# A change to a kernel

A Trainium2 kernel in Tile for eight cores. Each change is traced through the code before it is run; then its result is given, and at the end why.

## The inputs

From the reference program:

~~~python
kernel_name = 'mk_seq_postln_d1_jaxref_r8_d94f27'
~~~

The reference program's inputs, by name, type and shape, before any split over the cores:

~~~text
L0_attn_hidden_states: bfloat16 [1, 1024, 512]
L0_attn_in_proj_w: bfloat16 [18560, 512]
L0_attn_conv_w: bfloat16 [10240, 1, 4]
L0_attn_conv_b: bfloat16 [10240]
L0_attn_dt_bias: bfloat16 [128]
L0_attn_A_log: bfloat16 [128]
L0_attn_D: bfloat16 [128]
L0_attn_norm_w: bfloat16 [8192]
L0_attn_out_proj_w: bfloat16 [512, 8192]
L0_ffn_weight: bfloat16 [512, 512]
L0_ffn_bias: bfloat16 [512]
~~~

## The kernel

This version passes the check below.

~~~python
import numpy as np
import concourse.bass as bass
import concourse.tile as tile
from concourse import mybir
BF = mybir.dt.bfloat16
F32 = mybir.dt.float32
I32 = mybir.dt.int32
ACT = mybir.ActivationFunctionType
OP = mybir.AluOpType
AX = mybir.AxisListType
ENG = mybir.EngineType
GROUPS = [list(range(8))]
ALL8 = ("core_a", "core_b", "hbm")
L = 1024
H = 512
NCH = 8
Q = 128
BLK = 256
NBLK = 4
HC = 16
HD = 64
CH = HC * HD
NX = 8
MAGIC = 1.5 * 2.0 ** 22
TIE = 2e-6
def input_shard_spec():
    return {
        "L0_attn_dt_bias": (ALL8,),
        "L0_attn_A_log": (ALL8,),
        "L0_attn_D": (ALL8,),
        "L0_attn_norm_w": (ALL8,),
        "L0_attn_out_proj_w": (None, ALL8),
        "L0_ffn_weight": (ALL8, None),
    }
def kernel(tc, ins, outs):
    nc = tc.nc
    pe, act, dve, pool, sp = nc.tensor, nc.scalar, nc.vector, nc.gpsimd, nc.sync
    hid = ins["L0_attn_hidden_states"]
    w_in = ins["L0_attn_in_proj_w"]
    conv_w = ins["L0_attn_conv_w"]
    conv_b = ins["L0_attn_conv_b"]
    out = outs[0]
    neg_scr = nc.dram_tensor("neg_scr", (128, 3, Q), BF)
    pos_scr = nc.dram_tensor("pos_scr", (128, 3, Q), BF)
    import contextlib
    from itertools import chain, islice
    with contextlib.ExitStack() as ex:
        cpool = ex.enter_context(tc.sbuf_pool(name="const", bufs=1))
        big = ex.enter_context(tc.sbuf_pool(name="big", bufs=1))
        work = ex.enter_context(tc.sbuf_pool(name="work", bufs=2))
        psa = ex.enter_context(tc.psum_pool(name="psa", bufs=4))
        psd = ex.enter_context(tc.psum_pool(name="psd", bufs=2))
        pss = ex.enter_context(tc.psum_pool(name="pss", bufs=2))
        ex.enter_context(tc.manual_schedule())
        onesb = cpool.tile([128, 512], BF, name="onesb")
        dve.memset(onesb[:], 1.0)
        hT = big.tile([128, 4, L], BF, name="hT")
        wbcT = big.tile([128, 4, 272], BF, name="wbcT")
        wxT = big.tile([128, 4, CH], BF, name="wxT")
        wgT = big.tile([128, 4, CH], BF, name="wgT")
        woT = big.tile([128, NX, H], BF, name="woT")
        wrow = cpool.tile([128, 2, H], BF, name="wrow")
        dtrow = cpool.tile([16, H], BF, name="dtrow")
        sp.dma_start_transpose(out=hT[:, :, 0:256], in_=hid[0, 0:256, :])
        pida = act.partition_id()
        act.dma_start(out=wrow[:], in_=w_in[16384:18432, :].rearrange("(g r p) f -> r p g f", g=2, r=8)
                      [bass.ds(pida, 1)].rearrange("o p g f -> (o p) g f"))
        act.dma_start(out=dtrow[:], in_=w_in[bass.ds(pida * 16 + 18432, 16), :])
        sp.dma_start_transpose(out=hT[:, :, 256:512], in_=hid[0, 256:512, :])
        sp.dma_start_transpose(out=hT[:, :, 512:1024], in_=hid[0, 512:1024, :])
        pid = sp.partition_id()
        for i in range(2):
            sp.dma_start_transpose(out=wxT[:, :, i * 512:(i + 1) * 512],
                                   in_=w_in[bass.ds(pid * 1024 + 8192 + i * 512, 512), :])
        for i in range(2):
            sp.dma_start_transpose(out=wgT[:, :, i * 512:(i + 1) * 512],
                                   in_=w_in[bass.ds(pid * 1024 + i * 512, 512), :])
        cwrow = cpool.tile([10, 128, 4], BF, name="cwrow")
        cbrow = cpool.tile([2, 128], BF, name="cbrow")
        nwrow = cpool.tile([8, 128], BF, name="nwrow")
        cb2 = cpool.tile([128, 512], BF, name="cb2")
        dve.memset(cb2[:], 0.0)
        hvec = cpool.tile([128, 3, HC], BF, name="hvec")
        cwf = conv_w[:, 0, :]
        act.dma_start(out=cwrow[0:2], in_=cwf[8192:10240, :].rearrange("(g r p) k -> r g p k", g=2, r=8)
                      [bass.ds(pida, 1)].rearrange("o g p k -> (o g) p k"))
        act.dma_start(out=cwrow[2:10], in_=cwf[bass.ds(pida * 1024, 1024), :].rearrange("(i p) k -> i p k", i=8))
        act.dma_start(out=cbrow[:], in_=conv_b[8192:10240].rearrange("(g r p) -> r g p", g=2, r=8)
                      [bass.ds(pida, 1)].rearrange("o g p -> (o g) p"))
        act.dma_start(out=hvec[:, 0, :], in_=ins["L0_attn_dt_bias"][:].partition_broadcast(128))
        act.dma_start(out=hvec[:, 1, :], in_=ins["L0_attn_A_log"][:].partition_broadcast(128))
        cbv = conv_b[bass.ds(pid * 1024, 1024)].rearrange("(i q d) -> q i d", q=2, d=64)
        for q in range(2):
            sp.dma_start(out=cb2[64 * q:64 * q + 1, :].rearrange("o (i d) -> o i d", d=64), in_=cbv[q:q + 1])
        sp.dma_start(out=hvec[:, 2, :], in_=ins["L0_attn_D"][:].partition_broadcast(128))
        sp.dma_start_transpose(out=woT[:], in_=ins["L0_attn_out_proj_w"][:, :])
        sp.dma_start(out=nwrow[:], in_=ins["L0_attn_norm_w"][:].rearrange("(i p) -> i p", i=8))
        wq_in = cpool.tile([128, 2, 128], BF, name="wq_in")
        fbias = cpool.tile([128, H], BF, name="fbias")
        hown = cpool.tile([48, H], BF, name="hown")
        hown2 = cpool.tile([64, H], BF, name="hown2")
        h8 = cpool.tile([128, H], BF, name="h8")
        sp.dma_start(out=wq_in[:], in_=ins["L0_ffn_weight"][:, :].rearrange("o (u g i) -> (o u) g i", u=2, g=2))
        warm = psd.tile([128, 512], F32, name="warm", tag="d")
        for i in range(9):
            pe.matmul(warm[:], lhsT=onesb[:, 0:128], rhs=onesb[:], start=True, stop=True)
        ident = cpool.tile([128, 128], BF, name="ident")
        identf = cpool.tile([128, 128], F32, name="identf")
        id64 = cpool.tile([128, 64], BF, name="id64")
        triu = cpool.tile([128, 128], F32, name="triu")
        ntriu = cpool.tile([128, 128], F32, name="ntriu")
        tril1 = cpool.tile([128, 128], F32, name="tril1")
        ones = cpool.tile([128, 128], F32, name="ones")
        xbc = big.tile([128, 2, 3 + L], BF, name="xbc")
        xpre = big.tile([128, NX, 3 + L], BF, name="xpre")
        dl = cpool.tile([115, 2, NCH, Q], BF, name="dl")
        dr = [cpool.tile([115, 2, HC, 64], BF, name=f"dr{i}") for i in range(2)]
        dve.memset(ones[:], 1.0)
        pool.affine_select(out=ident[:], in_=onesb[:, 0:128], compare_op=OP.is_equal, fill=0.0, base=0,
                           pattern=[[-1, 128]], channel_multiplier=1)
        pool.affine_select(out=triu[:], in_=ones[:], compare_op=OP.is_ge, fill=0.0, base=0,
                           pattern=[[1, 128]], channel_multiplier=-1)
        pool.affine_select(out=tril1[:], in_=ones[:], compare_op=OP.is_gt, fill=0.0, base=0,
                           pattern=[[-1, 128]], channel_multiplier=1)
        dve.memset(xbc[:, :, 0:3], 0.0)
        dve.memset(xpre[:, :, 0:3], 0.0)
        dve.memset(dr[0][0:112, 0], 0.0)
        dve.tensor_tensor(id64[:], ident[:, 0:64], ident[:, 64:128], op=OP.add)
        dve.tensor_copy(identf[:], ident[:])
        dve.tensor_scalar(ntriu[:], triu[:], -1.0, None, op0=OP.mult)
        dve.tensor_copy(dl[64:115].rearrange("p a c j -> p (a c) j"),
                        onesb[64:115, 0:128].unsqueeze(1).broadcast_to((51, 2 * NCH, Q)))
        for k in range(2):
            pool.affine_select(out=dl[0:64, k], in_=onesb[0:64, 0:128].unsqueeze(1).broadcast_to((64, NCH, Q)),
                               compare_op=OP.is_ge, fill=0.0,
                               base=-(1 + 64 * k), pattern=[[0, NCH], [1, Q]], channel_multiplier=-1)
        pool.affine_select(out=dr[0][0:64, 0], in_=dr[0][0:64, 0], compare_op=OP.not_equal, fill=-1e30, base=0,
                           pattern=[[0, HC], [1, 64]], channel_multiplier=-1)
        for k in range(3):
            pool.affine_select(out=dr[0][64:112, 0], in_=dr[0][64:112, 0], compare_op=OP.not_equal, fill=1.0,
                               base=16 * k, pattern=[[1, HC], [0, 64]], channel_multiplier=-1)
        pcw = cpool.tile([128, 4, 10], F32, name="pcw")
        pcb = cpool.tile([128, 2], F32, name="pcb")
        pnw = cpool.tile([128, 8], F32, name="pnw")
        diagb = big.tile([128, 2, 4, 128], BF, name="diagb")
        diagx = big.tile([128, NX, 4, 64], BF, name="diagx")
        def make_diagx(i, eng):
            for k in range(4):
                eng.tensor_scalar(diagx[:, i, k, :], id64[:], pcw[:, k, 2 + i:3 + i], None, op0=OP.mult)
        bcT = big.tile([128, 2, L], BF, name="bcT")
        def proj_bc(b):
            ps = psa.tile([128, 2, BLK], F32, name="pre", tag="a")
            for u in range(2):
                for k in range(4):
                    pe.matmul(ps[:, u, :], lhsT=wbcT[:, k, u * 128:u * 128 + 128], rhs=hT[:, k, b * BLK:b * BLK + BLK],
                              start=(k == 0), stop=(k == 3))
            dve.tensor_copy(xbc[:, :, 3 + b * BLK:3 + b * BLK + BLK], ps[:])
        def conv_bc(u, hf):
            t0 = hf * 512
            ps = psa.tile([128, 512], F32, name="cbc", tag="a")
            for k in range(4):
                pe.matmul(ps[:], lhsT=diagb[:, u, k, :], rhs=xbc[:, u, t0 + k:t0 + k + 512],
                          start=(k == 0), stop=(k == 3))
            act.activation(bcT[:, u, t0:t0 + 512], ps[:], ACT.Silu, bias=pcb[:, u:u + 1])
        def params_T():
            pp = pss.tile([128, 4, 10], BF, name="pp", tag="s")
            for k in range(4):
                pe.transpose(pp[:, k, :], cwrow[:, :, k], ident[0:10, 0:10])
            dve.tensor_copy(pcw[:], pp[:])
            for i in range(2):
                for k in range(4):
                    dve.tensor_scalar(diagb[:, i, k, :], ident[:], pcw[:, k, i:i + 1], None, op0=OP.mult)
            pb_ = pss.tile([128, 2], BF, name="ppb", tag="s")
            pe.transpose(pb_[:], cbrow[:], ident[0:2, 0:2])
            dve.tensor_copy(pcb[:], pb_[:])
        for u in range(2):
            pw = psa.tile([128, 4, 128], BF, name="pw", tag="a")
            for k in range(4):
                pe.transpose(pw[:, k, :], wrow[:, u, k * 128:k * 128 + 128], ident[:])
            if u == 0:
                dve.tensor_copy(wbcT[:, :, 0:128], pw[:])
            else:
                act.activation(wbcT[:, :, 128:256], pw[:], ACT.Copy)
        pw = pss.tile([128, 4, 16], BF, name="pwd", tag="s")
        for k in range(4):
            pe.transpose(pw[:, k, :], dtrow[:, k * 128:k * 128 + 128], ident[0:16, 0:16])
        act.activation(wbcT[:, :, 256:272], pw[:], ACT.Copy)
        proj_bc(0)
        proj_bc(1)
        params_T()
        proj_bc(2)
        proj_bc(3)
        for i in range(4, 8):
            make_diagx(i, pool)
        dtp = psd.tile([128, NCH, HC], F32, name="dtp", tag="d")
        for c in range(NCH):
            for k in range(4):
                pe.matmul(dtp[:, c, :], lhsT=hT[:, k, c * Q:(c + 1) * Q], rhs=wbcT[:, k, 256:272],
                          start=(k == 0), stop=(k == 3))
        dtv = cpool.tile([128, NCH, HC], F32, name="dtv")
        dve.tensor_tensor(dtv[:], dtp[:], hvec[:, 0, :].unsqueeze(1).broadcast_to((128, NCH, HC)), op=OP.add)
        dt = cpool.tile([128, NCH, HC], F32, name="dt")
        aexp = cpool.tile([128, HC], F32, name="aexp")
        act.activation(aexp[:], hvec[:, 1, :], ACT.Exp)
        act.activation(dt[:], dtv[:], ACT.Softplus)
        ldt = cpool.tile([128, NCH, HC], F32, name="ldt")
        dve.tensor_scalar(ldt[:], dt[:], 2.0 ** -100, 2.0 ** 40, op0=OP.max, op1=OP.mult)
        act.activation(ldt[:], ldt[:], ACT.Ln)
        adt = cpool.tile([128, NCH, HC], F32, name="adt")
        dve.scalar_tensor_tensor(adt[:], dt[:], -1.0, aexp[:].unsqueeze(1).broadcast_to((128, NCH, HC)),
                                 op0=OP.mult, op1=OP.mult)
        adt2 = adt[:].rearrange("p c h -> p (c h)")
        for i in range(4):
            make_diagx(i, dve)
        for u, hf in ((0, 0), (1, 0)):
            conv_bc(u, hf)
        spl = cpool.tile([128, 2, 3, Q], BF, name="spl")
        edec = cpool.tile([128, 3, NCH, HC], F32, name="edec")
        ecum, etot = edec[:, 0], edec[:, 2]
        xsc = cpool.tile([128, NCH, HC], F32, name="xsc")
        def load_cum(c):
            for k in range(2):
                sp.dma_start(out=dr[c % 2][112:115, k],
                             in_=pos_scr[c * 16:c * 16 + 16, :, k * 64:k * 64 + 64].rearrange("h s i -> s h i"))
        def decays():
            cpt = psd.tile([128, 2, 128], F32, name="cpt", tag="d")
            pe.matmul(cpt[:, 0, :], lhsT=adt2, rhs=ntriu[:], start=True, stop=False)
            pe.matmul(cpt[:, 0, :], lhsT=ldt[:].rearrange("p c h -> p (c h)"), rhs=identf[:], start=False, stop=True)
            pe.matmul(cpt[:, 1, :], lhsT=adt2, rhs=triu[:], start=True, stop=True)
            cps = psd.tile([128, 3, 128], F32, name="cps", tag="d")
            pe.matmul(cps[:, 0, :], lhsT=triu[:], rhs=adt2, start=True, stop=True)
            pe.matmul(cps[:, 1, :], lhsT=tril1[:], rhs=adt2, start=True, stop=True)
            pe.matmul(cps[:, 2, :], lhsT=ones[:], rhs=adt2, start=True, stop=True)
            r1 = cpool.tile([128, 2, Q], F32, name="r1")
            r2 = cpool.tile([128, 2, Q], F32, name="r2")
            dve.tensor_scalar(r1[:, 0, :], cpt[:, 0, :], -40.0 * float(np.log(2.0)), None, op0=OP.add)
            dve.tensor_copy(r1[:, 1, :], cpt[:, 1, :])
            dve.tensor_copy(spl[:, :, 0, :], r1[:])
            dve.tensor_tensor(r2[:], r1[:], spl[:, :, 0, :], op=OP.subtract)
            dve.tensor_copy(spl[:, :, 1, :], r2[:])
            dve.tensor_tensor(r2[:], r2[:], spl[:, :, 1, :], op=OP.subtract)
            dve.tensor_copy(spl[:, :, 2, :], r2[:])
            sp.dma_start(out=neg_scr[:, :, :], in_=spl[:, 0])
            sp.dma_start(out=pos_scr[:, :, :], in_=spl[:, 1])
            for k in range(2):
                for s in range(3):
                    sp.dma_start(out=dl[64 + s * 16:80 + s * 16, k, :, :],
                                 in_=neg_scr[:, s, :].rearrange("(c h) j -> h c j", h=HC))
                if k == 0:
                    load_cum(0)
            load_cum(1)
            dve.tensor_copy(dr[0][0:112, 1], dr[0][0:112, 0])
            dve.tensor_copy(dr[1][0:112, 0], dr[0][0:112, 0])
            dve.tensor_copy(dr[1][0:112, 1], dr[0][0:112, 0])
            return cps
        def edecays(cps):
            act.activation(edec[:].rearrange("p a c h -> p a (c h)"), cps[:], ACT.Exp)
            dve.tensor_tensor(xsc[:], dt[:], edec[:, 1], op=OP.mult)
        xtok = [None] * NCH
        sgate = [None] * NCH
        def a_proj(b):
            t0 = b * BLK
            for g in range(4):
                ps = psa.tile([128, 2, BLK], F32, name="pre", tag="a")
                for u in range(2):
                    i = 2 * g + u
                    for k in range(4):
                        pe.matmul(ps[:, u, :], lhsT=wxT[:, k, i * 128:(i + 1) * 128], rhs=hT[:, k, t0:t0 + BLK],
                                  start=(k == 0), stop=(k == 3))
                dve.tensor_copy(xpre[:, 2 * g:2 * g + 2, 3 + t0:3 + t0 + BLK], ps[:])
                yield 2048
        def a_conv(c):
            xtok[c] = work.tile([128, CH], BF, name="xtok", bufs=4)
            xv = xtok[c][:].rearrange("p (i q d) -> p q i d", q=2, d=64)
            ps = [psa.tile([128, NX, 64], F32, name=f"cx{q}", tag="a") for q in range(2)]
            for q in range(2):
                r = slice(64 * q, 64 * q + 64)
                pe.matmul(ps[q][:], lhsT=onesb[r, 0:128], rhs=cb2[r, :], start=True, stop=False)
            for i in range(NX):
                if i == 4:
                    yield 1300
                for k in range(4):
                    for q in range(2):
                        r = slice(64 * q, 64 * q + 64)
                        pe.matmul(ps[q][:, i, :], lhsT=xpre[r, i, c * Q + k:c * Q + k + Q], rhs=diagx[r, i, k, :],
                                  start=False, stop=(k == 3 and i == NX - 1))
            for q in range(2):
                act.activation(xv[:, q], ps[q][:], ACT.Silu)
            if c > 1:
                make_xd(c)
                make_dx(c)
            yield 2600
        def a_gate(c):
            sgate[c] = work.tile([128, CH], BF, name="sgate", bufs=4)
            for hf in range(2):
                ps = psa.tile([128, 512], F32, name="gt", tag="a")
                for k in range(4):
                    pe.matmul(ps[:], lhsT=hT[:, k, c * Q:c * Q + Q], rhs=wgT[:, k, hf * 512:hf * 512 + 512],
                              start=(k == 0), stop=(k == 3))
                act.activation(sgate[c][:, hf * 512:hf * 512 + 512], ps[:], ACT.Silu)
                yield 2048
        def a_second(b):
            yield from a_conv(2 * b)
            yield from a_conv(2 * b + 1)
            yield from a_gate(2 * b)
            yield from a_gate(2 * b + 1)
        S = big.tile([128, CH], F32, name="S")
        Sb = [big.tile([128, CH], BF, name=f"Sb{i}") for i in range(2)]
        xattn = cpool.tile([48, H], F32, name="xattn")
        xlast = cpool.tile([80, H], F32, name="xlast")
        gmask = cpool.tile([128, NCH, Q], BF, name="gmask")
        btok = cpool.tile([128, NCH, Q], BF, name="btok")
        expd = [None] * NCH
        mt = [None] * NCH
        xdt = [None] * NCH
        dxt = [None] * NCH
        yt = [None] * NCH
        rstd = [None] * NCH
        def heads(ap):
            return ap.rearrange("p (h d) -> p h d", d=HD)
        def bc(v):
            return v.unsqueeze(2).broadcast_to((v.shape[0], v.shape[1], HD))
        def g_and_btok(hf):
            ps = pss.tile([128, 4, Q], F32, name="gp", tag="s")
            pb = pss.tile([128, 4, Q], BF, name="bt", tag="s")
            for u in range(4):
                c = 4 * hf + u
                ts_ = slice(c * Q, c * Q + Q)
                pe.matmul(ps[:, u, :], lhsT=bcT[:, 0, ts_], rhs=bcT[:, 1, ts_], start=True, stop=True)
                pe.transpose(pb[:, u, :], bcT[:, 0, ts_], ident[:])
            dve.tensor_copy(gmask[:, 4 * hf:4 * hf + 4, :], ps[:])
            dve.tensor_copy(btok[:, 4 * hf:4 * hf + 4, :], pb[:])
        def diffs(c):
            le = work.tile([128, HC, Q], BF, name="lexp", bufs=3)
            expd[c] = le
            d = dr[c % 2]
            for k in range(2):
                for hh in range(2):
                    ps = psd.tile([128, 8, 64], F32, name="dif", tag="d")
                    pe.matmul(ps[:], lhsT=dl[:, k, c, :], rhs=d[:, k, hh * 8:hh * 8 + 8, :], start=True, stop=True)
                    act.activation(le[:, hh * 8:hh * 8 + 8, k * 64:k * 64 + 64], ps[:], ACT.Exp)
                    yield 512
            if c + 2 < NCH:
                load_cum(c + 2)
        def make_m(c):
            mt[c] = work.tile([128, HC, Q], BF, name="m")
            dve.tensor_tensor(mt[c][:], expd[c][:], gmask[:, c, :].unsqueeze(1).broadcast_to((128, HC, Q)), op=OP.mult)
        def make_xd(c):
            if c < NCH - 1:
                xdt[c] = work.tile([128, CH], BF, name="xd")
                pool.tensor_tensor(heads(xdt[c][:]), heads(xtok[c][:]), bc(xsc[:, c, :]), op=OP.mult)
        def make_dx(c):
            dxt[c] = work.tile([128, CH], BF, name="dx")
            pool.tensor_tensor(heads(dxt[c][:]), heads(xtok[c][:]), bc(hvec[:, 2, :]), op=OP.mult)
        yps = [None] * NCH
        parts = [None] * NCH
        def transp(c):
            yp = psa.tile([128, NX, 128], BF, name="yp", tag="a")
            for i in range(NX):
                pe.transpose(yp[:, i, :], yt[c][:, i * 128:i * 128 + 128], ident[:])
            yT = work.tile([128, NX, 128], BF, name="yT")
            act.activation(yT[:], yp[:], ACT.Copy)
            yps[c] = yT
        def outproj(c):
            run(outproj_parts(c))
        def outproj_parts(c):
            op = psa.tile([128, H], F32, name="op", tag="a")
            for i in range(NX):
                if i == NX // 2:
                    yield
                pe.matmul(op[:], lhsT=yps[c][:, i, :], rhs=woT[:, i, :], start=(i == 0), stop=(i == NX - 1))
            parts[c] = work.tile([128, H], F32, name="part", bufs=4)
            if c < NCH - 1:
                act.activation(parts[c][:], op[:], ACT.Copy, scale=rstd[c][:])
            else:
                dve.scalar_tensor_tensor(parts[c][:], op[:], rstd[c][:], h8[:], op0=OP.mult, op1=OP.add)
            yield
        def exchange(c):
            part = parts[c]
            dst = xattn[16 * c:16 * c + 16, :] if c < 3 else xlast[16 * c - 48:16 * c - 32, :]
            with tc.collective(replica_groups=GROUPS, shared_outs=[dst], shared_ins=[part[:]], sems=1) as cc:
                inc = cc.remote_dma_broadcast_einops(dst, part[:], remote_sem=cc.sems[0],
                                                     reduce="R (S t) f -> S t f", op=OP.add)
                cc.wait_inc(cc.sems[0], inc, acquire=[dst], acquire_for_writing=[part[:]])
        def state(c):
            for hf in range(2):
                hs = slice(hf * 512, hf * 512 + 512)
                st = pss.tile([128, 512], F32, name="st", tag="s")
                pe.matmul(st[:], lhsT=btok[:, c, :], rhs=xdt[c][:, hs], start=True, stop=True)
                if c > 0:
                    dve.tensor_tensor(S[:, hs], S[:, hs], st[:], op=OP.add)
                else:
                    dve.tensor_copy(S[:, hs], st[:])
        def state_out(c):
            act.activation(Sb[c % 2][:], S[:], ACT.Copy)
            if c + 1 < NCH - 1:
                pool.tensor_tensor(heads(S[:]), heads(S[:]), bc(etot[:, c + 1, :]), op=OP.mult)
        def y_off(c):
            t1 = work.tile([128, CH], BF, name="t1")
            for hf in range(2):
                hs = slice(hf * 512, hf * 512 + 512)
                yo = pss.tile([128, 512], F32, name="yo", tag="s")
                pe.matmul(yo[:], lhsT=bcT[:, 1, c * Q:c * Q + Q], rhs=Sb[(c - 1) % 2][:, hs], start=True, stop=True)
                dve.tensor_tensor(heads(t1[:, hs]), heads(yo[:]), bc(ecum[:, c, hf * 8:hf * 8 + 8]), op=OP.mult)
            return t1
        def y_diag(c, hf, t1, dx_on_pe):
            hs = slice(hf * 512, hf * 512 + 512)
            yd = pss.tile([128, 512], F32, name="yd", tag="s")
            if dx_on_pe:
                pe.matmul(yd[:], lhsT=ident[:], rhs=dxt[c][:, hs], start=True, stop=False)
            for h in range(8):
                hh = hf * 8 + h
                pe.matmul(yd[:, h * 64:h * 64 + 64], lhsT=mt[c][:, hh, :], rhs=xtok[c][:, hh * 64:hh * 64 + 64],
                          start=not dx_on_pe, stop=(h == 7) if dx_on_pe else True)
            y = yt[c]
            if t1 is None:
                dve.tensor_tensor(y[:, hs], yd[:], sgate[c][:, hs], op=OP.mult)
            else:
                dve.tensor_tensor(y[:, hs], yd[:], t1[:, hs], op=OP.add)
        def y_gate(c, hs):
            dve.tensor_tensor(yt[c][:, hs], yt[c][:, hs], sgate[c][:, hs], op=OP.mult)
        def y_square(c):
            ss = work.tile([128, 1], F32, name="ss")
            sq = work.tile([128, CH], BF, name="sq", bufs=1)
            act.activation(sq[:], yt[c][:], ACT.Square, accum_out=ss[:])
            rstd[c] = rsqrt(ss[:], 1.0 / CH, "rg", work)
        ALLC = slice(0, CH)
        def slot(c):
            yt[c] = work.tile([128, CH], BF, name="y")
            if c > 0:
                state(c)
            yield
            t1 = None
            if c > 0:
                t1 = y_off(c)
                yield
            state_out(c)
            if c > 0:
                if c % 2 == 1:
                    make_m(c + 1)
                transp(c - 1)
                yield
                dve.tensor_tensor(t1[:], t1[:], dxt[c][:], op=OP.add)
            for hf in range(2):
                y_diag(c, hf, t1, c == 0)
                yield
            if c > 0:
                y_gate(c, ALLC)
                outproj(c - 1)
                if c % 2 == 0:
                    exchange(c - 1)
                yield
            if c % 2 == 1:
                y_square(c)
        def last_slots():
            c = NCH - 2
            yt[c] = work.tile([128, CH], BF, name="y")
            yt[c + 1] = work.tile([128, CH], BF, name="y")
            gate = a_gate(c + 1)
            state(c)
            state_out(c)
            next(gate)
            t1 = y_off(c)
            next(gate)
            transp(c - 1)
            y_diag(c, 0, t1, True)
            y_diag(c, 1, t1, True)
            y_gate(c, ALLC)
            t1 = y_off(c + 1)
            op5 = outproj_parts(c - 1)
            next(op5)
            transp(c)
            y_diag(c + 1, 0, t1, True)
            y_diag(c + 1, 1, t1, True)
            next(op5)
            exchange(c - 1)
            y_square(c)
            y_gate(c + 1, slice(0, 512))
            y_gate(c + 1, slice(512, CH))
            op6 = outproj_parts(c)
            next(op6)
            c += 1
            yp = psa.tile([128, NX, 128], BF, name="yp", tag="a")
            yT = work.tile([128, NX, 128], BF, name="yT")
            for hf in range(2):
                for i in range(4 * hf, 4 * hf + 4):
                    pe.transpose(yp[:, i, :], yt[c][:, i * 128:i * 128 + 128], ident[:])
                dve.tensor_copy(yT[:, 4 * hf:4 * hf + 4, :], yp[:, 4 * hf:4 * hf + 4, :])
            yps[c] = yT
            next(op6)
            exchange(c - 1)
            y_square(c)
            outproj(c)
            exchange(c)
            warm = psd.tile([128, 512], F32, name="warm", tag="d")
            for i in range(33):
                pe.matmul(warm[:], lhsT=onesb[:, 0:128], rhs=onesb[:], start=True, stop=True)
        def run(gen):
            for _ in gen:
                pass
        def weave(g1, g2, n):
            g1, g2 = iter(g1), iter(g2)
            live = True
            while live:
                live = False
                for _ in range(n):
                    if next(g1, None) is not None:
                        live = True
                        yield 1
                if next(g2, None) is not None:
                    live = True
                    yield 1
        def braid(main, fill, late, n, side=None):
            fl = iter(fill)
            for _ in range(n):
                next(fl, None)
            for _ in main:
                for _ in range(n):
                    next(fl, None)
                    if side is not None:
                        next(side, None)
            for _ in fl:
                if side is not None:
                    next(side, None)
            for g in late:
                run(g)
        def spaced(g):
            for v in g:
                yield v
                yield 0
                yield 0
        def to_grid(v, shape, nm, pl):
            e = pl.tile(shape, I32, name=nm + "e")
            m = pl.tile(shape, F32, name=nm + "m")
            dve.tensor_scalar(e[:], v.bitcast(I32), 0x7F800000, None, op0=OP.bitwise_and)
            dve.tensor_scalar(m[:], e[:].bitcast(F32), 1.0, MAGIC, op0=OP.max, op1=OP.mult)
            t = pl.tile(shape, F32, name=nm + "t")
            dve.tensor_tensor(t[:], v, m[:], op=OP.add)
            dve.tensor_tensor(t[:], t[:], m[:], op=OP.subtract)
            return t
        mhalf = cpool.tile([128, 1], F32, name="mhalf")
        pool.memset(mhalf[:], -0.5)
        def rsqrt(v, scale, nm, pl):
            n = v.shape[0]
            a = pl.tile([n, 1], F32, name=nm + "a")
            r = pl.tile([n, 1], F32, name=nm + "r")
            pool.tensor_scalar(a[:], v, scale, 1e-5, op0=OP.mult, op1=OP.add)
            pool.tensor_tensor(r[:], a[:], mhalf[0:n, :], op=OP.pow)
            return r
        wqT_own = cpool.tile([128, 4, 64], BF, name="wqT_own")
        wqt = cpool.tile([128, 2, 128], BF, name="wqt")
        wqT = cpool.tile([128, 4, 8, 64], BF, name="wqT")
        def prep_ffn_weight():
            wamax = cpool.tile([128, 2], F32, name="wamax")
            dve.tensor_reduce(wamax[:], wq_in[:], AX.X, OP.max, apply_absolute_value=True)
            wscale = cpool.tile([128, 2], F32, name="wscale")
            yield
            dve.tensor_scalar(wscale[:], wamax[:], 1.0 / 6.0, None, op0=OP.mult)
            winv = cpool.tile([128, 2], F32, name="winv")
            dve.reciprocal(winv[:], wscale[:])
            wv = cpool.tile([128, 2, 128], F32, name="wv")
            for g in range(2):
                dve.tensor_scalar(wv[:, g, :], wq_in[:, g, :], winv[:, g:g + 1], TIE, op0=OP.mult, op1=OP.subtract)
            yield
            wg = to_grid(wv[:], [128, 2, 128], "wg", cpool)
            yield
            for g in range(2):
                dve.tensor_scalar(wqt[:, g, :], wg[:, g, :], wscale[:, g:g + 1], None, op0=OP.mult)
            yield
        def pass_ffn_weight():
            wqp = psa.tile([128, 2, 128], BF, name="wqp", tag="a")
            for g in range(2):
                pe.transpose(wqp[:, g, :], wqt[:, g, :], ident[:])
            for g in range(2):
                dve.tensor_copy(wqT_own[:].rearrange("p (u g) o -> p g u o", g=2)[:, g],
                                wqp[:, g, :].rearrange("p (o u) -> p u o", u=2))
            gather_ffn_weight()
        def gather_ffn_weight():
            with tc.collective(replica_groups=GROUPS, shared_outs=[wqT[:]], sems=1) as cc:
                inc = cc.remote_dma_broadcast_einops(wqT[:], wqT_own[:], remote_sem=cc.sems[0],
                                                     repeat="R p k o -> S p k R o")
                cc.wait_inc(cc.sems[0], inc, acquire=[wqT[:]])
        def fold_norm():
            pn = psa.tile([128, 8], BF, name="ppn", tag="a")
            pe.transpose(pn[:], nwrow[:], ident[0:8, 0:8])
            dve.tensor_copy(pnw[:], pn[:])
            for i in range(NX):
                dve.tensor_scalar(woT[:, i, :], woT[:, i, :], pnw[:, i:i + 1], None, op0=OP.mult)
        def layer_stats(src, n, nm):
            st = cpool.tile([n, 6], F32, name=nm + "s")
            mv = cpool.tile([n, 2], F32, name=nm + "v")
            dve.bn_stats(st[:], src)
            dve.bn_aggr(mv[:], st[:])
            return mv, rsqrt(mv[:, 1:2], 1.0, nm, cpool)
        fbuf = cpool.tile([80, 4, H], F32, name="fbuf")
        def ffn(x0, n, nm, result):
            if nm == "p":
                dve.tensor_tensor(x0, x0, hown[:], op=OP.add)
                yield
            bufs = [fbuf[0:n, k, :] for k in range(4)]
            mv, rs = layer_stats(x0, n, nm + "l")
            yield
            d = bufs[0]
            am = cpool.tile([n, 5], F32, name=nm + "am")
            dve.tensor_scalar(d, x0, mv[:, 0:1], None, op0=OP.subtract)
            dve.tensor_reduce(am[:, 0:1], d, AX.X, OP.max, apply_absolute_value=True)
            yield
            dve.reciprocal(am[:, 1:2], am[:, 0:1])
            dve.tensor_scalar(am[:, 4:5], rs[:], 2.0, None, op0=OP.mult)
            dve.tensor_scalar(am[:, 2:3], am[:, 1:2], 6.0, am[:, 4:5], op0=OP.mult, op1=OP.max)
            v = bufs[1]
            dve.tensor_scalar(v, d, am[:, 2:3], TIE, op0=OP.mult, op1=OP.subtract)
            yield
            e, m = bufs[2], bufs[3]
            dve.tensor_scalar(e.bitcast(I32), v.bitcast(I32), 0x7F800000, None, op0=OP.bitwise_and)
            dve.tensor_scalar(m, e, 1.0, MAGIC, op0=OP.max, op1=OP.mult)
            yield
            dve.tensor_tensor(v, v, m, op=OP.add)
            yield
            xq = cpool.tile([n, H], BF, name=nm + "q")
            dve.tensor_tensor(xq[:], v, m, op=OP.subtract)
            yield
            dve.tensor_scalar(am[:, 3:4], am[:, 0:1], rs[:], 3.0, op0=OP.mult, op1=OP.min)
            dve.tensor_scalar(am[:, 3:4], am[:, 3:4], 1.0 / 6.0, None, op0=OP.mult)
            dve.scalar_tensor_tensor(d, d, rs[:], fbias[0:n, :], op0=OP.mult, op1=OP.add)
            yield
            qp = psa.tile([128, 4, n], BF, name="qp", tag="a")
            for i in range(4):
                pe.transpose(qp[:, i, :], xq[:, i * 128:i * 128 + 128], ident[0:n, 0:n])
            qT = cpool.tile([128, 4, n], BF, name=nm + "qT")
            dve.tensor_scalar(qT[:], qp[:], 6.0, -6.0, op0=OP.min, op1=OP.max)
            yield
            fp = psa.tile([n, H], F32, name="fp", tag="a")
            for i in range(4):
                pe.matmul(fp[:], lhsT=qT[:, i, :], rhs=wqT[:, i].rearrange("p r o -> p (r o)"),
                          start=(i == 0), stop=(i == 3))
            dve.scalar_tensor_tensor(d, fp[:], am[:, 3:4], d, op0=OP.mult, op1=OP.add)
            mv, rs = layer_stats(d, n, nm + "k")
            yield
            mine = cpool.tile([n, H], BF, name=nm + "o")
            dve.tensor_scalar(mine[:], d, mv[:, 0:1], rs[:], op0=OP.subtract, op1=OP.mult)
            result.append(mine)
        def gather(every, mine):
            with tc.collective(replica_groups=GROUPS, shared_outs=[every], sems=1) as cc:
                inc = cc.remote_dma_broadcast_einops(every, mine[:], remote_sem=cc.sems[0],
                                                     repeat="R p f -> S p R f")
                cc.wait_inc(cc.sems[0], inc, acquire=[every])
        first = []
        first_pass = ffn(xattn[:], 48, "p", first)
        conv_bc(0, 1)
        cps = decays()
        conv_bc(1, 1)
        edecays(cps)
        run(a_proj(0))
        run(a_gate(0))
        run(a_gate(1))
        fold_norm()
        run(a_conv(0))
        make_xd(0)
        make_dx(0)
        run(a_conv(1))
        make_xd(1)
        make_dx(1)
        diff0 = diffs(0)
        g_and_btok(0)
        next(diff0)
        next(diff0)
        g_and_btok(1)
        proj1 = a_proj(1)
        next(proj1)
        state(0)
        run(weave(diff0, proj1, 1))
        make_m(0)
        sides = {1: prep_ffn_weight(), 4: chain([0] * 5, islice(first_pass, 8)), 5: spaced(first_pass)}
        for c in range(NCH - 2):
            b = c // 2 + 1
            fill = []
            if c % 2 == 0 and b < NBLK:
                ds = [diffs(c + 1), diffs(c + 2)] + ([diffs(c + 3)] if c == 4 else [])
                pieces = a_proj(b) if c > 0 else iter(())
                fill = chain([next(pieces, 0)], weave((v for g in ds for v in g), pieces, 2))
            elif b < NBLK:
                gs = [a_conv(2 * b), a_conv(2 * b + 1), a_gate(2 * b)]
                fill = (v for g in gs for v in g)
            late = [a_gate(c + 1)] if c in (2, 4) else []
            braid(slot(c), fill, [], 2 if c % 2 == 0 else 1, sides.get(c))
            if c % 2 == 0:
                y_square(c)
            for g in late:
                run(g)
            if c == 0:
                sp.dma_start(out=fbias[:], in_=ins["L0_ffn_bias"][:].partition_broadcast(128))
                sp.dma_start(out=h8[:], in_=hid[0, 896:1024, :])
                for u in range(7):
                    t = hown[16 * u:16 * u + 16, :] if u < 3 else hown2[16 * u - 48:16 * u - 32, :]
                    sp.dma_start(out=t, in_=hid[0, bass.ds(pid * 16 + 128 * u, 16), :])
            if c in (1, 4):
                run(sides[c])
            if c == 1:
                pass_ffn_weight()
            if c == 2:
                act.activation(h8[:], h8[:], ACT.Copy, scale=0.125)
            if c % 2 == 0:
                make_m(c + 1)
            if c == 4:
                mt[7] = expd[7]
                pool.tensor_tensor(mt[7][:], expd[7][:], gmask[:, 7, :].unsqueeze(1).broadcast_to((128, HC, Q)),
                                   op=OP.mult)
            if c % 2 == 1:
                exchange(c - 1)
        every1 = xpre[0:48, :, 0:512]
        every2 = wxT[0:80].rearrange("p k (a f) -> p (k a) f", a=2)
        ov = out[0].rearrange("(c r t) f -> c t r f", c=NCH, r=8)
        run(sides[5])
        gather(every1, first[0])
        for c in range(3):
            sp.dma_start(out=ov[c], in_=every1[16 * c:16 * c + 16])
        last_slots()
        dve.tensor_tensor(xlast[0:64, :], xlast[0:64, :], hown2[:], op=OP.add)
        second = []
        run(ffn(xlast[:], 80, "r", second))
        gather(every2, second[0])
        for c in range(5):
            (sp if c % 2 == 0 else act).dma_start(out=ov[3 + c], in_=every2[16 * c:16 * c + 16])
~~~

## The check

Each version is built for the chip and then run in the instruction-level simulator with its race detector on. The run must end, and the outputs must be finite and agree with the reference within bounds. A version can fail by a data race, a semaphore race, a deadlock, NaN or inf, wrong values, a read of memory that it has not written, or a refusal by the build. The simulator fills memory that was never written with NaN and refuses most reads of bytes that still belong to an earlier tile. Tile gives a tile its slot at its first write; tiles of one tag take their slots in the order in which the code first writes them, while other ready work may be reordered; a deadlock over slots is found when the kernel is built.

## Change 1, to the kernel above

~~~diff
--- before.py
+++ after.py
@@ -43,7 +43,7 @@
     neg_scr = nc.dram_tensor("neg_scr", (128, 3, Q), BF)
     pos_scr = nc.dram_tensor("pos_scr", (128, 3, Q), BF)
     import contextlib
-    from itertools import chain, islice
+    from itertools import chain
     with contextlib.ExitStack() as ex:
         cpool = ex.enter_context(tc.sbuf_pool(name="const", bufs=1))
         big = ex.enter_context(tc.sbuf_pool(name="big", bufs=1))
@@ -97,8 +97,8 @@
         sp.dma_start(out=nwrow[:], in_=ins["L0_attn_norm_w"][:].rearrange("(i p) -> i p", i=8))
         wq_in = cpool.tile([128, 2, 128], BF, name="wq_in")
         fbias = cpool.tile([128, H], BF, name="fbias")
-        hown = cpool.tile([48, H], BF, name="hown")
-        hown2 = cpool.tile([64, H], BF, name="hown2")
+        hown = cpool.tile([64, H], BF, name="hown")
+        hown2 = cpool.tile([48, H], BF, name="hown2")
         h8 = cpool.tile([128, H], BF, name="h8")
         sp.dma_start(out=wq_in[:], in_=ins["L0_ffn_weight"][:, :].rearrange("o (u g i) -> (o u) g i", u=2, g=2))
         warm = psd.tile([128, 512], F32, name="warm", tag="d")
@@ -306,8 +306,8 @@
             yield from a_gate(2 * b + 1)
         S = big.tile([128, CH], F32, name="S")
         Sb = [big.tile([128, CH], BF, name=f"Sb{i}") for i in range(2)]
-        xattn = cpool.tile([48, H], F32, name="xattn")
-        xlast = cpool.tile([80, H], F32, name="xlast")
+        xattn = cpool.tile([64, H], F32, name="xattn")
+        xlast = cpool.tile([64, H], F32, name="xlast")
         gmask = cpool.tile([128, NCH, Q], BF, name="gmask")
         btok = cpool.tile([128, NCH, Q], BF, name="btok")
         expd = [None] * NCH
@@ -377,7 +377,7 @@
             yield
         def exchange(c):
             part = parts[c]
-            dst = xattn[16 * c:16 * c + 16, :] if c < 3 else xlast[16 * c - 48:16 * c - 32, :]
+            dst = xattn[16 * c:16 * c + 16, :] if c < 4 else xlast[16 * c - 64:16 * c - 48, :]
             with tc.collective(replica_groups=GROUPS, shared_outs=[dst], shared_ins=[part[:]], sems=1) as cc:
                 inc = cc.remote_dma_broadcast_einops(dst, part[:], remote_sem=cc.sems[0],
                                                      reduce="R (S t) f -> S t f", op=OP.add)
@@ -466,6 +466,7 @@
             y_diag(c, 0, t1, True)
             y_diag(c, 1, t1, True)
             y_gate(c, ALLC)
+            y_square(c)
             t1 = y_off(c + 1)
             op5 = outproj_parts(c - 1)
             next(op5)
@@ -474,9 +475,9 @@
             y_diag(c + 1, 1, t1, True)
             next(op5)
             exchange(c - 1)
-            y_square(c)
             y_gate(c + 1, slice(0, 512))
             y_gate(c + 1, slice(512, CH))
+            y_square(c + 1)
             op6 = outproj_parts(c)
             next(op6)
             c += 1
@@ -489,11 +490,12 @@
             yps[c] = yT
             next(op6)
             exchange(c - 1)
-            y_square(c)
             outproj(c)
             exchange(c)
+            root = work.tile([1, 1], F32, name="root")
+            act.activation(root[:], ones[0:1, 0:1], ACT.Sqrt)
             warm = psd.tile([128, 512], F32, name="warm", tag="d")
-            for i in range(33):
+            for i in range(34):
                 pe.matmul(warm[:], lhsT=onesb[:, 0:128], rhs=onesb[:], start=True, stop=True)
         def run(gen):
             for _ in gen:
@@ -524,11 +526,6 @@
                     next(side, None)
             for g in late:
                 run(g)
-        def spaced(g):
-            for v in g:
-                yield v
-                yield 0
-                yield 0
         def to_grid(v, shape, nm, pl):
             e = pl.tile(shape, I32, name=nm + "e")
             m = pl.tile(shape, F32, name=nm + "m")
@@ -540,6 +537,8 @@
             return t
         mhalf = cpool.tile([128, 1], F32, name="mhalf")
         pool.memset(mhalf[:], -0.5)
+        eps = cpool.tile([128, 1], F32, name="eps")
+        pool.memset(eps[:], 1e-5)
         def rsqrt(v, scale, nm, pl):
             n = v.shape[0]
             a = pl.tile([n, 1], F32, name=nm + "a")
@@ -586,13 +585,18 @@
             dve.tensor_copy(pnw[:], pn[:])
             for i in range(NX):
                 dve.tensor_scalar(woT[:, i, :], woT[:, i, :], pnw[:, i:i + 1], None, op0=OP.mult)
-        def layer_stats(src, n, nm):
+        def layer_stats(src, n, nm, root=False):
             st = cpool.tile([n, 6], F32, name=nm + "s")
             mv = cpool.tile([n, 2], F32, name=nm + "v")
             dve.bn_stats(st[:], src)
             dve.bn_aggr(mv[:], st[:])
+            if root:
+                r = cpool.tile([n, 1], F32, name=nm + "r")
+                act.activation(r[:], mv[:, 1:2], ACT.Sqrt, bias=eps[0:n, :])
+                dve.reciprocal(r[:], r[:])
+                return mv, r
             return mv, rsqrt(mv[:, 1:2], 1.0, nm, cpool)
-        fbuf = cpool.tile([80, 4, H], F32, name="fbuf")
+        fbuf = cpool.tile([64, 4, H], F32, name="fbuf")
         def ffn(x0, n, nm, result):
             if nm == "p":
                 dve.tensor_tensor(x0, x0, hown[:], op=OP.add)
@@ -610,6 +614,9 @@
             dve.tensor_scalar(am[:, 2:3], am[:, 1:2], 6.0, am[:, 4:5], op0=OP.mult, op1=OP.max)
             v = bufs[1]
             dve.tensor_scalar(v, d, am[:, 2:3], TIE, op0=OP.mult, op1=OP.subtract)
+            pool.tensor_scalar(am[:, 3:4], am[:, 0:1], rs[:], 3.0, op0=OP.mult, op1=OP.min)
+            pool.tensor_scalar(am[:, 3:4], am[:, 3:4], 1.0 / 6.0, None, op0=OP.mult)
+            pool.scalar_tensor_tensor(d, d, rs[:], fbias[0:n, :], op0=OP.mult, op1=OP.add)
             yield
             e, m = bufs[2], bufs[3]
             dve.tensor_scalar(e.bitcast(I32), v.bitcast(I32), 0x7F800000, None, op0=OP.bitwise_and)
@@ -619,10 +626,6 @@
             yield
             xq = cpool.tile([n, H], BF, name=nm + "q")
             dve.tensor_tensor(xq[:], v, m, op=OP.subtract)
-            yield
-            dve.tensor_scalar(am[:, 3:4], am[:, 0:1], rs[:], 3.0, op0=OP.mult, op1=OP.min)
-            dve.tensor_scalar(am[:, 3:4], am[:, 3:4], 1.0 / 6.0, None, op0=OP.mult)
-            dve.scalar_tensor_tensor(d, d, rs[:], fbias[0:n, :], op0=OP.mult, op1=OP.add)
             yield
             qp = psa.tile([128, 4, n], BF, name="qp", tag="a")
             for i in range(4):
@@ -635,7 +638,7 @@
                 pe.matmul(fp[:], lhsT=qT[:, i, :], rhs=wqT[:, i].rearrange("p r o -> p (r o)"),
                           start=(i == 0), stop=(i == 3))
             dve.scalar_tensor_tensor(d, fp[:], am[:, 3:4], d, op0=OP.mult, op1=OP.add)
-            mv, rs = layer_stats(d, n, nm + "k")
+            mv, rs = layer_stats(d, n, nm + "k", nm == "r")
             yield
             mine = cpool.tile([n, H], BF, name=nm + "o")
             dve.tensor_scalar(mine[:], d, mv[:, 0:1], rs[:], op0=OP.subtract, op1=OP.mult)
@@ -646,7 +649,7 @@
                                                      repeat="R p f -> S p R f")
                 cc.wait_inc(cc.sems[0], inc, acquire=[every])
         first = []
-        first_pass = ffn(xattn[:], 48, "p", first)
+        first_pass = ffn(xattn[:], 64, "p", first)
         conv_bc(0, 1)
         cps = decays()
         conv_bc(1, 1)
@@ -671,7 +674,7 @@
         state(0)
         run(weave(diff0, proj1, 1))
         make_m(0)
-        sides = {1: prep_ffn_weight(), 4: chain([0] * 5, islice(first_pass, 8)), 5: spaced(first_pass)}
+        sides = {1: prep_ffn_weight(), 5: chain([0] * 2, first_pass)}
         for c in range(NCH - 2):
             b = c // 2 + 1
             fill = []
@@ -692,11 +695,10 @@
                 sp.dma_start(out=fbias[:], in_=ins["L0_ffn_bias"][:].partition_broadcast(128))
                 sp.dma_start(out=h8[:], in_=hid[0, 896:1024, :])
                 for u in range(7):
-                    t = hown[16 * u:16 * u + 16, :] if u < 3 else hown2[16 * u - 48:16 * u - 32, :]
+                    t = hown[16 * u:16 * u + 16, :] if u < 4 else hown2[16 * u - 64:16 * u - 48, :]
                     sp.dma_start(out=t, in_=hid[0, bass.ds(pid * 16 + 128 * u, 16), :])
-            if c in (1, 4):
+            if c == 1:
                 run(sides[c])
-            if c == 1:
                 pass_ffn_weight()
             if c == 2:
                 act.activation(h8[:], h8[:], ACT.Copy, scale=0.125)
@@ -708,17 +710,17 @@
                                    op=OP.mult)
             if c % 2 == 1:
                 exchange(c - 1)
-        every1 = xpre[0:48, :, 0:512]
-        every2 = wxT[0:80].rearrange("p k (a f) -> p (k a) f", a=2)
+        every1 = xpre[0:64, :, 0:512]
+        every2 = wxT[0:64].rearrange("p k (a f) -> p (k a) f", a=2)
         ov = out[0].rearrange("(c r t) f -> c t r f", c=NCH, r=8)
         run(sides[5])
         gather(every1, first[0])
-        for c in range(3):
+        for c in range(4):
             sp.dma_start(out=ov[c], in_=every1[16 * c:16 * c + 16])
         last_slots()
-        dve.tensor_tensor(xlast[0:64, :], xlast[0:64, :], hown2[:], op=OP.add)
+        dve.tensor_tensor(xlast[0:48, :], xlast[0:48, :], hown2[:], op=OP.add)
         second = []
-        run(ffn(xlast[:], 80, "r", second))
+        run(ffn(xlast[:], 64, "r", second))
         gather(every2, second[0])
-        for c in range(5):
-            (sp if c % 2 == 0 else act).dma_start(out=ov[3 + c], in_=every2[16 * c:16 * c + 16])
+        for c in range(4):
+            (sp if c % 2 == 0 else act).dma_start(out=ov[4 + c], in_=every2[16 * c:16 * c + 16])
~~~

### Trace

1. The diff, in order.
- `islice` leaves the import.
- `hown` becomes 64 rows and `hown2` 48; `xattn` becomes 64 and `xlast` 64. `exchange` splits at `c < 4`.
- `last_slots`: `y_square(6)` moves to just after `y_gate(6)`; `y_square(7)` moves ahead of `op6`. A new work tile `root` receives a Sqrt; 34 warm matmuls replace 33.
- `spaced` goes; `eps` arrives; `layer_stats` gains a `root` branch; `fbuf` becomes 64 rows.
- `ffn`: three operations move from `dve` to `pool` and earlier, and one yield disappears.
- First pass: n=64, woven only into slot 5. The `hown` loads, `every1`, `every2` and output loops are re-split.

2. Row arithmetic. `exchange`: c=0 gives xattn[0:16], c=3 gives xattn[48:64], c=4 gives xlast[0:16], c=7 gives xlast[48:64]. Loads: u=0..3 fill hown[0:64]; u=4 fills hown2[0:16] and u=6 fills hown2[32:48]. `xlast[0:48]` plus `hown2[:]` covers chunks 4 to 6, while chunk 7 has its residual through `h8[:]`, scaled by 0.125 on eight cores. Outputs: ov[0..3] from every1, ov[4..7] from every2 rows 0 to 63. All eight chunks are written once, and every row has its residual once.

3. Are all four exchanges recorded before the first pass reads `xattn`? exchange(0) follows loop c=1, exchange(1) is in slot(2), exchange(2) follows c=3, and exchange(3) is in slot(4) by `if c % 2 == 0: exchange(c - 1)`. The side starts in c=5. Its first operation, `dve.tensor_tensor(x0, x0, hown[:], op=OP.add)`, is therefore traced after all four, each with `acquire=[dst]`. The earlier c=4 side would have been too soon for chunk 3, and it is gone along with its `run`.

4. Braid at c=5, by hand. b=3, so the fill is conv(6), conv(7) and gate(6), with n=1. Before slot: conv6 first half. After yield 1: conv6 second half, side 0. Yield 2: conv7 first half, side 0. Then `transp(4)` takes one psa tile while conv7 holds two, so three of four. Yield 3: conv7 second half, side residual add. Yields 4 and 5: the two halves of gate(6), with side statistics then `am`. Yield 6: the fill is exhausted; the side computes v and the pool operations. `run(sides[5])` finishes after exchange(4). Can `qp` or `fp` then be blocked by an open psa tile? conv7 has already been read by its Silu, gate(6) is closed, and `qp` and `fp` are each written and read between two yields. Every needed release comes from an instruction recorded earlier, so no slot cycle forms.

5. Moved pool operations. `pool.scalar_tensor_tensor(d, d, rs[:], fbias[0:n, :], ...)` overwrites d; does anything later need the old d? The readers of old d are the abs-max reduction and `dve.tensor_scalar(v, d, am[:, 2:3], ...)`, both recorded before. The next use is the final `dve.scalar_tensor_tensor(d, fp[:], am[:, 3:4], d, ...)`, which wants the folded value. Tile orders the write after the read of v across engines. `am[:, 3:4]` is written by pool, rewritten by pool, then read by dve; its partitions stay on the same Q7 core, and `am[:, 4:5]` is a different column.

6. Legality of these operations on pool: all operands are SBUF (`fbuf`, `cpool`), so the PSUM prohibition in the Trainium skill's GPSIMD reference does not apply. `rs` is an [n,1] F32 scalar, and fbias is BF16 beside F32, as before. Whether the scalar-tensor-tensor form is offered on this engine is not stated by the Trainium skill; no printed line refuses it. This is the main residual risk.

7. The Sqrt branch. `eps` is memset by pool to 1e-5 across 128 partitions before any use; `bias=eps[0:n, :]` is [64,1]. mv[:, 1:2] is a nonnegative variance, and eps keeps the root positive, so `dve.reciprocal(r[:], r[:])` is finite. The name "rkr" is used once: the second statistics call for "r" returns before `rsqrt`. "rlr" and work's "rgr" are separate. The Trainium skill's ScalarE page gives Sqrt a loose budget but a measured maximum of 58 ULP on [1,2), small for a BF16 result. The table load is inserted when the kernel is built.

8. `root`: input `ones[0:1, 0:1]` was memset early; the output is a [1,1] work tile that nobody reads. It has one writer and cannot hold back another tag. `warm` writes the same tile one more time with `start=True`.

9. Moved squares. `rgr` has two slots: rstd[6] reuses rstd[4]'s, whose reader is outproj(4) in slot(5). rstd[7] reuses rstd[5]'s, whose reader is the second `next(op5)`. New order: y_square(6), next(op5), ..., next(op5), exchange(5), gates of 7, y_square(7). The reader precedes the reuse. `sq` has one slot and its writes are on one engine. `ss[7]` needs only ss[5]'s read by pool, earlier. yt[6] is fully gated before its Square; both halves of yt[7] are gated before its own. rstd[6] precedes the second `next(op6)`, and rstd[7] precedes outproj(7). Nothing closes a loop.

10. Gather destinations. `every1 = xpre[0:64, :, 0:512]` overlays columns that a_conv(0..3) and the start of a_conv(4) read. a_conv(7) is recorded at c=5, before `gather`, and `shared_outs=[every]` names the region. `every2` is [64, 8, 512] over `wxT[0:64]`; the last a_proj finished in c=4. Shapes fit "S p R f" with R=8.

11. Space and names. Row counts do not change bytes per partition, since free sizes stay equal; `eps` and two `root` slots add tens of bytes, one "rka" tile leaves, and the two qT tiles go from 384+640 to 512+512. `fbuf` of 64 rows serves both passes at n=64. No remaining use of `islice` or `spaced` is printed.

12. Weighing. No certain fault was found. The riskiest new access is the early in-place overwrite of d on pool, closed by v's read being recorded just before it; next is exchange(3) against the first pass, closed by slot(4) preceding the side at c=5. A build refusal of the moved pool instruction remains a smaller possibility. The forecast is a pass.

Verdict before the run: it passes the check (chance of passing: 85 in 100).

### Result

The version was refused by the build.

~~~text
ValueError: I-1891: Engine Pool is invalid for TensorScalarPtr instruction. Must be DVE. A scalar_tensor_tensor runs only on the Vector engine (DVE), and the compiler refuses the program. Use nc.vector.scalar_tensor_tensor
~~~

## Trying a fix

Step 6 left this open: the refused TensorScalarPtr on Pool is the moved `pool.scalar_tensor_tensor(d, d, rs[:], fbias[0:n, :], ...)`, the only such call printed on `pool`. Two Pool instructions of forms the passing kernel already uses must replace it; returning it to `dve` would undo the move.

~~~diff
--- before.py
+++ after.py
@@ -617,5 +617,6 @@
             pool.tensor_scalar(am[:, 3:4], am[:, 0:1], rs[:], 3.0, op0=OP.mult, op1=OP.min)
             pool.tensor_scalar(am[:, 3:4], am[:, 3:4], 1.0 / 6.0, None, op0=OP.mult)
-            pool.scalar_tensor_tensor(d, d, rs[:], fbias[0:n, :], op0=OP.mult, op1=OP.add)
+            pool.tensor_scalar(d, d, rs[:], None, op0=OP.mult)
+            pool.tensor_tensor(d, d, fbias[0:n, :], op=OP.add)
             yield
             e, m = bufs[2], bufs[3]
~~~

`make_diagx(i, pool)` already runs a pointer-scalar multiply on Pool, and `make_xd` a `tensor_tensor` of BF16 with F32, so both forms build. The product is stored in F32 `d` before the bias is added, and both operations keep every row on its Q7 core. No tile or semaphore is added. The remaining risk is a fault that the refusal hid, in the moved squares, the Sqrt branch or the new row split; it looks small. Chance of passing: 86 in 100.

The patched version passed the check.

The run confirms that the build accepts the two Pool instructions in both passes and that the values agree with the reference; the patched version was not run on a chip. The patch cures the fault and adds no order beyond what `d` requires. The fold stays on Pool, and what is given up is its single fused instruction. `dve.scalar_tensor_tensor` on the same line is another place to mend, but no run tested it.

## Why change 1 failed

The rule that decides the case comes from the build's message: a scalar_tensor_tensor is an instruction of the Vector engine alone, wherever its operands lie. Buffers, shapes and order play no part. `ffn` serves both passes, so each would emit the refused instruction. Before the change the same operation stood as `dve.scalar_tensor_tensor(d, d, rs[:], fbias[0:n, :], ...)`, and the engine it named was what made it legal.

On a chip. The build refuses this version, so no program exists and nothing reaches a chip.

The trace in hindsight. Step 6 reached the right line, said that "no printed line refuses it", and moved on with the question open; step 12 then ranked a refusal as "a smaller possibility". The missing check was a precedent for each moved operation. Before the change, every `scalar_tensor_tensor` is on `dve` (in `adt`, `outproj_parts` and `ffn`), while `pool` computes with `affine_select`, `memset`, `tensor_tensor` and `tensor_scalar`. Two of the three moved lines are `tensor_scalar`, which had a Pool precedent in `rsqrt` with constants and in `make_diagx(i, pool)` with a per-partition scalar; the third had none. That pattern did not prove a refusal, but it singled out the line. On Pool, the patched version uses only instructions with such a precedent, although the first moved line joins a per-partition scalar and a constant in one `tensor_scalar`, which no earlier Pool line did; the run that passed shows that the build accepts it.

Step 10 names "the start of a_conv(4)" among the readers of the columns of `xpre` that `every1` overlays, 0 to 511. With `c * Q + k` its first column is 512, so only a_conv(0) to a_conv(3) read there.

To carry over. When a change moves an instruction from the Vector engine to Pool, check for that exact instruction form that Pool accepts it; SBUF operands alone do not make it legal, and a scalar_tensor_tensor is Vector only.
